# New stage order for the software-pipelined attention and routing couple loop, across the TensorE, VectorE and ScalarE streams

A Trainium2 kernel in raw Bass, reviewed for correctness before it was run.

## The reference

~~~python
import numpy as np
import jax
import jax.numpy as jnp
def _softmax(x, axis=-1):
    return jax.nn.softmax(x, axis=axis)
def _gelu(x):
    return jax.nn.gelu(x, approximate=True)
def _silu(x):
    return jax.nn.silu(x)
def _sigmoid(x):
    return jax.nn.sigmoid(x)
def _layernorm(x, axis=-1, eps=1e-05):
    m = jnp.mean(x, axis=axis, keepdims=True)
    v = jnp.var(x, axis=axis, keepdims=True)
    return (x - m) / jnp.sqrt(v + eps)
def _scatter_add(tgt, idx, src, axis=0):
    return tgt.at[idx].add(src)
def _segment_sum(src, seg, n):
    return jax.ops.segment_sum(src, seg, n)
kernel_name = 'mk_lm_tower_d1_tok_ids768_r4_1a2ed3'
def setup_inputs(seed: int=0):
    np.random.seed(seed)
    _w = jnp.asarray
    def _rec_inputs():
        import jax
        import jax.numpy as jnp
        _rk = jax.random.key(seed)
        x = jax.random.randint(jax.random.fold_in(_rk, 1), (16, 128), 0, 128, jnp.int32)
        mask_BS_i1_0 = jnp.where(jnp.ones((16, 128), dtype=bool), 1, 0).astype(jnp.int32)
        return (x, mask_BS_i1_0)
    x, mask_BS_i1_0 = _rec_inputs()
    def _L0_tok_setup():
        import jax, jax.numpy as jnp
        import numpy as np
        VOCAB = 8000
        D_MODEL = 192
        MAX_LEN = 128
        TYPE_VOCAB = 2
        PADDING_IDX = 1
        LN_EPS = 1e-12
        key = jax.random.key(seed)
        k1, k2, k3, k4, k5, k6 = jax.random.split(key, 6)
        B, S = (8, 1024)
        x = jax.random.randint(k1, (B, S), 0, MAX_LEN, dtype=jnp.int64)
        token_type_ids = jax.random.randint(k2, (B, S), 0, TYPE_VOCAB, dtype=jnp.int64)
        tok_table = jax.random.normal(k3, (VOCAB, D_MODEL), dtype=jnp.float32) * 0.02
        tok_table = tok_table.at[PADDING_IDX].set(0.0)
        pos_table = jax.random.normal(k4, (MAX_LEN, D_MODEL), dtype=jnp.float32) * 0.02
        type_table = jax.random.normal(k5, (TYPE_VOCAB, D_MODEL), dtype=jnp.float32) * 0.02
        gamma = jnp.ones((D_MODEL,), dtype=jnp.float32)
        beta = jnp.zeros((D_MODEL,), dtype=jnp.float32)
        return {'x': x, 'token_type_ids': token_type_ids, 'tok_table': tok_table, 'pos_table': pos_table, 'type_table': type_table, 'gamma': gamma, 'beta': beta}
    _L0_tok_all = _L0_tok_setup()
    _L0_tok_in = {k: v for k, v in _L0_tok_all.items() if k in ('tok_table', 'pos_table', 'type_table', 'gamma', 'beta')}
    del _L0_tok_all
    def _L0_attn_setup():
        import jax, jax.numpy as jnp
        import numpy as np
        import math
        B, L, DM = (4, 512, 192)
        H = 12
        FD = 16
        HD = DM // H
        EPS = 1e-12
        CHUNK = 128
        def taylor_exp(x):
            d = x.shape[-1]
            r2 = math.sqrt(2.0)
            rd = math.sqrt(float(d))
            rrd = math.sqrt(rd)
            x2 = (x[..., :, None] * x[..., None, :]).reshape(x.shape[:-1] + (d * d,)) / r2
            ones = jnp.ones(x.shape[:-1] + (1,), dtype=x.dtype)
            return jnp.concatenate([ones, x / rrd, x2 / rd], axis=-1)
        def linear_attn_causal(q, k, v, eps):
            b, h, l, D = q.shape
            e = v.shape[-1]
            n = l // CHUNK
            qc = q.reshape(b, h, n, CHUNK, D).transpose(2, 0, 1, 3, 4)
            kc = k.reshape(b, h, n, CHUNK, D).transpose(2, 0, 1, 3, 4)
            vc = v.reshape(b, h, n, CHUNK, e).transpose(2, 0, 1, 3, 4)
            mask = jnp.tril(jnp.ones((CHUNK, CHUNK), dtype=q.dtype))
            def step(carry, xs):
                S, s = carry
                qi, ki, vi = xs
                inner = jnp.einsum('bhcd,bhmd->bhcm', qi, ki) * mask
                num = jnp.einsum('bhcd,bhde->bhce', qi, S) + jnp.einsum('bhcm,bhme->bhce', inner, vi)
                den = jnp.einsum('bhcd,bhd->bhc', qi, s) + jnp.einsum('bhcd,bhcd->bhc', qi, jnp.cumsum(ki, axis=2))
                S = S + jnp.einsum('bhcd,bhce->bhde', ki, vi)
                s = s + ki.sum(axis=2)
                return ((S, s), num / (den + eps)[..., None])
            S0 = jnp.zeros((b, h, D, e), dtype=q.dtype)
            s0 = jnp.zeros((b, h, D), dtype=q.dtype)
            _, y = jax.lax.scan(step, (S0, s0), (qc, kc, vc))
            return y.transpose(1, 2, 0, 3, 4).reshape(b, h, l, e)
        key = jax.random.key(seed)
        k0, k1, k2, k3, k4 = jax.random.split(key, 5)
        hidden_states = jax.random.normal(k0, (B, L, DM), dtype=jnp.float32)
        scale = 1.0 / math.sqrt(DM)
        Wq = jax.random.normal(k1, (DM, H * FD), dtype=jnp.float32) * scale
        Wk = jax.random.normal(k2, (DM, H * FD), dtype=jnp.float32) * scale
        Wv = jax.random.normal(k3, (DM, H * HD), dtype=jnp.float32) * scale
        Wo = jax.random.normal(k4, (H * HD, DM), dtype=jnp.float32) * scale
        return {'hidden_states': hidden_states, 'Wq': Wq, 'Wk': Wk, 'Wv': Wv, 'Wo': Wo}
    _L0_attn_all = _L0_attn_setup()
    _L0_attn_in = {k: v for k, v in _L0_attn_all.items() if k in ('Wq', 'Wk', 'Wv', 'Wo')}
    del _L0_attn_all
    def _L0_ffn_setup():
        import jax, jax.numpy as jnp
        import numpy as np
        B, M, D = (32, 196, 192)
        N, P, H = (64, 1, 768)
        EPS = 1e-12
        def _l2norm(v, axis):
            n = jnp.sqrt(jnp.sum(v * v, axis=axis, keepdims=True))
            return v / jnp.maximum(n, EPS)
        key = jax.random.key(seed)
        ks = jax.random.split(key, 7)
        x = jax.random.normal(ks[0], (B, M, D), dtype=jnp.float32)
        phi = jax.random.normal(ks[1], (D, N, P), dtype=jnp.float32) * (1.0 / D ** 0.5)
        scale = jnp.ones((1,), dtype=jnp.float32)
        w1 = jax.random.normal(ks[2], (N, D, H), dtype=jnp.float32) * (1.0 / D ** 0.5)
        b1 = jnp.zeros((N, H), dtype=jnp.float32)
        w2 = jax.random.normal(ks[3], (N, H, D), dtype=jnp.float32) * (1.0 / H ** 0.5)
        b2 = jnp.zeros((N, D), dtype=jnp.float32)
        return {'x': x, 'phi': phi, 'scale': scale, 'w1': w1, 'b1': b1, 'w2': w2, 'b2': b2}
    _L0_ffn_all = _L0_ffn_setup()
    _L0_ffn_in = {k: v for k, v in _L0_ffn_all.items() if k in ('phi', 'scale', 'w1', 'b1', 'w2', 'b2')}
    del _L0_ffn_all
    return {'x': x, 'mask_BS_i1_0': mask_BS_i1_0, 'L0_tok_tok_table': _L0_tok_in['tok_table'], 'L0_tok_pos_table': _L0_tok_in['pos_table'], 'L0_tok_type_table': _L0_tok_in['type_table'], 'L0_tok_gamma': _L0_tok_in['gamma'], 'L0_tok_beta': _L0_tok_in['beta'], 'L0_attn_Wq': _L0_attn_in['Wq'], 'L0_attn_Wk': _L0_attn_in['Wk'], 'L0_attn_Wv': _L0_attn_in['Wv'], 'L0_attn_Wo': _L0_attn_in['Wo'], 'L0_ffn_phi': _L0_ffn_in['phi'], 'L0_ffn_scale': _L0_ffn_in['scale'], 'L0_ffn_w1': _L0_ffn_in['w1'], 'L0_ffn_b1': _L0_ffn_in['b1'], 'L0_ffn_w2': _L0_ffn_in['w2'], 'L0_ffn_b2': _L0_ffn_in['b2']}
def reference(x, mask_BS_i1_0, L0_tok_tok_table, L0_tok_pos_table, L0_tok_type_table, L0_tok_gamma, L0_tok_beta, L0_attn_Wq, L0_attn_Wk, L0_attn_Wv, L0_attn_Wo, L0_ffn_phi, L0_ffn_scale, L0_ffn_w1, L0_ffn_b1, L0_ffn_w2, L0_ffn_b2):
    import jax
    import jax.numpy as jnp
    def _L0_tok_ref(x, token_type_ids, tok_table, pos_table, type_table, gamma, beta):
        import jax, jax.numpy as jnp
        import numpy as np
        VOCAB = 8000
        D_MODEL = 192
        MAX_LEN = 128
        TYPE_VOCAB = 2
        PADDING_IDX = 1
        LN_EPS = 1e-12
        emb = tok_table[x] + pos_table[x] + type_table[token_type_ids]
        mean = jnp.mean(emb, axis=-1, keepdims=True)
        var = jnp.mean(jnp.square(emb - mean), axis=-1, keepdims=True)
        out = (emb - mean) * jax.lax.rsqrt(var + LN_EPS) * gamma + beta
        return out
    def _L0_attn_ref(hidden_states, Wq, Wk, Wv, Wo):
        import jax, jax.numpy as jnp
        import numpy as np
        import math
        B, L, DM = (4, 512, 192)
        H = 12
        FD = 16
        HD = DM // H
        EPS = 1e-12
        CHUNK = 128
        def taylor_exp(x):
            d = x.shape[-1]
            r2 = math.sqrt(2.0)
            rd = math.sqrt(float(d))
            rrd = math.sqrt(rd)
            x2 = (x[..., :, None] * x[..., None, :]).reshape(x.shape[:-1] + (d * d,)) / r2
            ones = jnp.ones(x.shape[:-1] + (1,), dtype=x.dtype)
            return jnp.concatenate([ones, x / rrd, x2 / rd], axis=-1)
        def linear_attn_causal(q, k, v, eps):
            b, h, l, D = q.shape
            e = v.shape[-1]
            n = l // CHUNK
            qc = q.reshape(b, h, n, CHUNK, D).transpose(2, 0, 1, 3, 4)
            kc = k.reshape(b, h, n, CHUNK, D).transpose(2, 0, 1, 3, 4)
            vc = v.reshape(b, h, n, CHUNK, e).transpose(2, 0, 1, 3, 4)
            mask = jnp.tril(jnp.ones((CHUNK, CHUNK), dtype=q.dtype))
            def step(carry, xs):
                S, s = carry
                qi, ki, vi = xs
                inner = jnp.einsum('bhcd,bhmd->bhcm', qi, ki) * mask
                num = jnp.einsum('bhcd,bhde->bhce', qi, S) + jnp.einsum('bhcm,bhme->bhce', inner, vi)
                den = jnp.einsum('bhcd,bhd->bhc', qi, s) + jnp.einsum('bhcd,bhcd->bhc', qi, jnp.cumsum(ki, axis=2))
                S = S + jnp.einsum('bhcd,bhce->bhde', ki, vi)
                s = s + ki.sum(axis=2)
                return ((S, s), num / (den + eps)[..., None])
            S0 = jnp.zeros((b, h, D, e), dtype=q.dtype)
            s0 = jnp.zeros((b, h, D), dtype=q.dtype)
            _, y = jax.lax.scan(step, (S0, s0), (qc, kc, vc))
            return y.transpose(1, 2, 0, 3, 4).reshape(b, h, l, e)
        b, l, _ = hidden_states.shape
        q = (hidden_states @ Wq).reshape(b, l, H, FD).transpose(0, 2, 1, 3)
        k = (hidden_states @ Wk).reshape(b, l, H, FD).transpose(0, 2, 1, 3)
        v = (hidden_states @ Wv).reshape(b, l, H, HD).transpose(0, 2, 1, 3)
        q = taylor_exp(q)
        k = taylor_exp(k)
        y = linear_attn_causal(q, k, v, EPS)
        y = y.transpose(0, 2, 1, 3).reshape(b, l, H * HD)
        return y @ Wo
    def _L0_ffn_ref(x, phi, scale, w1, b1, w2, b2):
        import jax, jax.numpy as jnp
        import numpy as np
        B, M, D = (32, 196, 192)
        N, P, H = (64, 1, 768)
        EPS = 1e-12
        def _l2norm(v, axis):
            n = jnp.sqrt(jnp.sum(v * v, axis=axis, keepdims=True))
            return v / jnp.maximum(n, EPS)
        xn = _l2norm(x, axis=2)
        phin = scale * _l2norm(phi, axis=0)
        logits = jnp.einsum('bmd,dnp->bmnp', xn, phin)
        d = jax.nn.softmax(logits, axis=1)
        b_, m_, n_, p_ = logits.shape
        c = jax.nn.softmax(logits.reshape(b_, m_, n_ * p_), axis=-1).reshape(b_, m_, n_, p_)
        xs = jnp.einsum('bmd,bmnp->bnpd', xn, d)
        h = jax.nn.gelu(jnp.einsum('bnpd,ndh->bnph', xs, w1) + b1[None, :, None, :], approximate=False)
        ys = jnp.einsum('bnph,nhd->bnpd', h, w2) + b2[None, :, None, :]
        y = jnp.einsum('bnpd,bmnp->bmd', ys, c)
        return y
    h = _L0_tok_ref(x, mask_BS_i1_0, L0_tok_tok_table, L0_tok_pos_table, L0_tok_type_table, L0_tok_gamma, L0_tok_beta)
    h = h + _L0_attn_ref(_layernorm(h, axis=-1), L0_attn_Wq, L0_attn_Wk, L0_attn_Wv, L0_attn_Wo)
    h = h + _L0_ffn_ref(_layernorm(h, axis=-1), L0_ffn_phi, L0_ffn_scale, L0_ffn_w1, L0_ffn_b1, L0_ffn_w2, L0_ffn_b2)
    return h
_drawn_inputs = setup_inputs
def setup_inputs(seed=0):
    import zlib
    import numpy as np
    out = dict(_drawn_inputs(seed))
    spreads = {'L0_tok_gamma': (1.0, 0.2),
     'L0_tok_beta': (0.0, 0.1),
     'L0_ffn_b1': (0.0, 0.8),
     'L0_ffn_b2': (0.0, 0.784)}
    factors = {'L0_ffn_phi': 8.0, 'L0_ffn_w1': 8.0, 'L0_ffn_w2': 8.0}
    for name, (base, spread) in spreads.items():
        noise = np.random.default_rng([zlib.crc32(name.encode()), seed]).standard_normal(out[name].shape)
        drawn = base * np.exp(spread * noise) if base else spread * noise
        out[name] = jnp.asarray(drawn.astype(out[name].dtype))
    for name, factor in factors.items():
        out[name] = (out[name] * factor).astype(out[name].dtype)
    return out
~~~

## The kernel before

This version passed the check below.

Parts that the change does not touch are left out, as marked.

~~~python
from contextlib import ExitStack
import concourse.bass as bass
from concourse import mybir
F32 = mybir.dt.float32
I32 = mybir.dt.int32
U32 = mybir.dt.uint32
ACT = mybir.ActivationFunctionType
ALU = mybir.AluOpType
AX = mybir.AxisListType
P = 128
B, S = 16, 128
D = 192
HD = D // 2
H, FD = 12, 16
HH = H // 2
NE, F = 64, 768
NC, J = 8, 2
NPAIR = NE // 2
G = 8
NG = NE // G
GP = G // 2
KT1 = 2 * D // P
KT2 = F // P
SLOTS = 2 * GP
W1C = KT1 * F
W2C = 2 * KT2 * D
SLOT = W1C + W2C
LATE = 7620
TABLES = (8000, 128, 2)
MAGIC = float(0x5F3759DF)
PROJECT = ["XT'", "QK0'", "QK1'", "V'"]
ORDER = ["S0", "S1", "XT'", "XN~", "PV0", "QK0'", "LT~", "YT0", "PV1", "QK1'", "LN~", "YN0", "DT~", "WO0", "YT1",
         "V'", "YN1", "XS~", "CT~", "WO1"]
def shared_uses(order):
    marked = [s for s in order if s[-1] in "'~"]
    return {s: (n % 2, n // 2) for n, s in enumerate(marked)}
def tower_kernel(nc, x, types, tok_table, pos_table, type_table, gamma, beta, wq, wk, wv, wo, phi, scale,
                 w1, b1, w2, b2, out):
    with ExitStack() as ctx:
        def sb(name, cols, parts=P):
            return ctx.enter_context(nc.sbuf_tensor(name, [parts, cols], F32))
        def sem(name):
            return ctx.enter_context(nc.semaphore(name))
        ring = sb("ring", SLOTS * SLOT)
        hidden = sb("hidden", B * D)[:, :].rearrange("p (b d) -> p b d", b=B)
        slots_t = sb("slots_t", KT1 * NPAIR * 32)[:, :].rearrange("p (k n c) -> p k n c", k=KT1, n=NPAIR)
        combine_t = sb("combine_t", B * S)[:, :].rearrange("p (b m) -> p b m", b=B)
        ident = sb("ident", P)[:, :]
        b1_t = sb("b1_t", KT2 * NE)[:, :].rearrange("p (t n) -> p t n", t=KT2)
        odd = sb("odd", 1)[:, :].bitcast(I32)
        late = sb("late", LATE)
        def carve(tensor, at, sizes):
            views = []
            for n in sizes:
                views.append(tensor[:, at:at + n])
                at += n
            return views, at
        (slot_out, h_sb, h_t, act_t, staged0, staged1, y_sb0, y_sb1), end = carve(
            late, 0, [B * D, F, F, F, KT1 * GP * 32, KT1 * GP * 32, D, D])
        assert end <= LATE
        slot_out = slot_out.rearrange("p (b d) -> p b d", b=B)
        h_sb = h_sb.rearrange("p (t c) -> p t c", t=KT2)
        h_t = h_t.rearrange("p (t e b) -> p t e b", t=KT2, e=G)
        act_t = act_t.rearrange("p (t r) -> p t r", t=KT2)
        staged = [s.rearrange("p (k n c) -> p k n c", k=KT1, n=GP) for s in (staged0, staged1)]
        y_sb = [y_sb0, y_sb1]
        def w1_slot(k):
            return ring[:, k * SLOT:k * SLOT + W1C].rearrange("p (k f) -> p k f", k=KT1)
        def w2_slot(k):
            return ring[:, k * SLOT + W1C:(k + 1) * SLOT].rearrange("p (e t d) -> p e t d", e=2, t=KT2)
        EARLY_SLOT = 6
# ... lines 72 to 74 left out
        (ids, phi_sq, phi_w, b1_sb), _ = carve(probs, 0, [6 * S, 2 * NE, 4 * NE, F])
        (emb, emb_sum, xa, v_aug, xn, yn, pv_sb, exp_d, log_t, disp, disp_t, log_c, exp_c, comb, w_qkv, w_o, mask,
         head_mask, phi_sb, phi_n, gam, bet, small, ones), end = carve(
            late, 0, [3 * J * D, J * D, J * D, J * H * 32, J * D, D, 3 * S, P, P, P, P, J * NE, J * NE, 2 * J * NE,
# ... lines 79 to 81 left out
        emb_sum = emb_sum.rearrange("p (j d) -> p j d", j=J)
        xa = xa.rearrange("p (j d) -> p j d", j=J)
        xa_t = xa_t.rearrange("p (c m) -> p c m", c=2)
        q_t = q_t.rearrange("p (c m) -> p c m", c=2)
# ... lines 86 to 100 left out
        psum = ctx.enter_context(nc.psum_tensor("psum", [P, 8, 512], F32))
        PV_BANK, Y_BANK, WO_BANK, SHARED_BANK = 3, 4, 5, 6
# ... lines 103 to 118 left out
        hidden_ready = sem("hidden_ready")
        xa_ready = sem("xa_ready")
        phi_squared = sem("phi_squared")
        phi_summed = sem("phi_summed")
# ... lines 123 to 166 left out
        y_dram = nc.dram_tensor("slot_outputs", [NE * B, D], F32, kind="Internal").ap()
        nexts, prevs = len(PROJECT), len([s for s in ORDER if "~" in s])
        both = (nexts + prevs) // 2
        before_loop = 2 * (nexts // 2)
        def shared(stage, c):
            mark_free = [s for s in ORDER if (runs_next(c) or "'" not in s) and (runs_prev(c) or "~" not in s)]
            bank, before = shared_uses(PROJECT if c is None else mark_free)[stage]
            if c is None:
                return bank, before
            if type(c) is int and c == 0:
                return bank, nexts // 2 + before
            if type(c) is int and c == NC:
                return bank, before_loop + both * (NC - 2) + prevs // 2 + before
            return bank, c * both + (before_loop - both + before)
        def runs_self(c):
            return type(c) is not int or c < NC
        def runs_next(c):
            return type(c) is not int or c < NC - 1
        def runs_embed(c):
            return type(c) is not int or c < NC - 2
        def runs_prev(c):
            return type(c) is not int or c > 0
        def couples(eng, body):
            body(0)
# ... lines 191 to 195 left out
        def runs(stage, c):
            if "'" in stage:
                return runs_next(c)
            return runs_prev(c) if "~" in stage else runs_self(c)
        def wait_free(eng, stage, c):
            bank, before = shared(stage, c)
            eng.wait_ge(shared_free[bank], before + 1)
        def first(i):
            return type(i) is int and i == 0
        def groups(eng, group):
            group(0, 0)
# ... lines 207 to 210 left out
        def apart(eng):
            eng.sem_inc(waits_apart, 1)
        def turn(pe, to, of, rows):
            return pe.transpose(to, of, ident[0:rows, 0:rows])
        block = ctx.enter_context(nc.Block())
        @block.sync
        def _(sp):
# ... lines 218 to 236 left out
            for slot in range(EARLY_SLOT + 1):
                sp.wait_ge(gathered, 16 * 3 * J * min(slot + 3, NC))
                load_w1(slot, w1_pairs[slot])
                if slot < EARLY_SLOT:
                    load_w2(slot, w2_pairs[slot])
            wait_free(sp, "CT~", NC)
            load_w1(SLOTS - 1, w1_pairs[SLOTS - 1])
            for slot in range(EARLY_SLOT, SLOTS):
                load_w2(slot, w2_pairs[slot])
            sp.dma_start(slot_out[NE:P], b2.unsqueeze(1).to_broadcast([NE, B, D])).then_inc(b2_loaded, 16)
            with sp.Fori(1, NG // 2) as i:
                for u in range(2):
                    sp.wait_ge(w1_used, 2 * i + (u - 1))
                    for slot in range(GP * u, GP * (u + 1)):
                        load_w1(slot, w1_pairs[bass.ds(i * SLOTS + slot, 1)].squeeze(0))
                    sp.wait_ge(w2_used, 2 * i + (u - 1))
                    for slot in range(GP * u, GP * (u + 1)):
                        load_w2(slot, w2_pairs[bass.ds(i * SLOTS + slot, 1)].squeeze(0))
            for i in range(2):
                sp.wait_ge(y_stored[i], 16 * (NG // 2))
            sp.dma_start(slot_out[0:NE], y_dram.rearrange("(n b) d -> n b d", b=B)).then_inc(y_loaded, 16)
            for c in range(NC):
                sp.wait_ge(added, J * (c + 1))
                sp.dma_start(out[J * c:J * (c + 1)].rearrange("b m d -> m b d"),
                             hidden[:, J * c:J * (c + 1), :]).then_inc(out_stored, 16)
            sp.wait_ge(out_stored, 16 * NC)
        @block.gpsimd
        def _(pool):
# ... lines 265 to 285 left out
            def gather(k):
                if not first(k):
                    pool.wait_ge(emb_summed, k)
                pool.tensor_copy(id_couple, id_all[:, :, bass.ds(k * J, J)]).then_inc(ids_staged, 1)
                pool.wait_ge(ids_staged, k + 1)
                apart(pool)
                for t, table in enumerate((tok_table, pos_table, type_table)):
                    for j in range(J):
                        pool.indirect_dma_start(
                            out=emb[:, t, j, :], out_offset=None, in_=table,
                            in_offset=bass.IndirectOffsetOnAxis(ap=id_couple[:, t, j:j + 1], axis=0),
                        ).then_inc(gathered, 16)
            def scale_shift(k):
                part = hidden[:, bass.ds(k * J, J), :]
                pool.wait_ge(emb_normed, k + 1)
                pool.tensor_tensor(part, part, gam.unsqueeze(1).to_broadcast([P, J, D]), ALU.mult)\
# ... lines 302 to 310 left out
            scale_shift(NC - 1)
            wait_free(pool, "XS~", NC)
            wait_free(pool, "CT~", NC)
            def stage(i, u):
                if not first(i):
                    pool.wait_ge(w1_used, 2 * i + (u - 1))
                pool.tensor_copy(staged[u], slots_t[:, :, bass.ds(i * SLOTS + GP * u, GP), :])\
                    .then_inc(slots_staged, 1)
            groups(pool, stage)
        @block.tensor
        def _(pe):
            pe.wait_ge(consts_ready, 7)
            def project(stage, c):
                bank, before = shared(stage, c)
                to = psum[:, SHARED_BANK + bank, :]
                if type(before) is not int or before > 0:
                    pe.wait_ge(shared_free[bank], before)
                if stage == "XT'":
                    pe.wait_ge(xa_ready, 1 if c is None else c + 2)
                    for half in range(2):
                        for j in range(J):
                            mm = turn(pe, to[0:HD, (half * J + j) * S:(half * J + j + 1) * S],
                                      xa[:, j, half * HD:(half + 1) * HD], P)
                elif stage[:2] == "QK":
                    wait_free(pe, "XT'", c)
                    for half in range(2):
                        at = int(stage[2]) * D + half * HD
                        for k in range(2):
                            mm = pe.matmul(to[0:HD, half * J * S:(half + 1) * J * S], w_qkv[0:HD, k, at:at + HD],
                                           xa_t[0:HD, k, :], start=(k == 0), stop=(k == 1))
                else:
                    for j in range(J):
                        for k in range(2):
# ... lines 344 to 391 left out
            def route(stage, c):
                bank, before = shared(stage, c)
                to = psum[:, SHARED_BANK + bank, :]
                pe.wait_ge(shared_free[bank], before)
                if stage == "XN~":
                    pe.wait_ge(xn_ready, c)
                    for half in range(2):
                        for j in range(J):
                            mm = turn(pe, to[0:HD, (half * J + j) * S:(half * J + j + 1) * S],
                                      xn[:, j, half * HD:(half + 1) * HD], P)
                elif stage == "LT~":
                    wait_free(pe, "XN~", c)
                    for j in range(J):
                        for k in range(2):
                            mm = pe.matmul(to[NE * j:NE * (j + 1), 0:S], phi_n2[0:HD, k, :],
                                           xn_t[0:HD, k, j * S:(j + 1) * S], start=(k == 0), stop=(k == 1),
                                           skip_group_check=True)
                elif stage == "LN~":
                    wait_free(pe, "LT~", c)
                    mm = turn(pe, to[:, 0:P], log_t, P)
                elif stage == "DT~":
                    pe.wait_ge(disp_ready, c)
                    mm = turn(pe, to[:, 0:P], disp, P)
                elif stage == "XS~":
                    wait_free(pe, "DT~", c)
                    for j in range(J):
                        even, oddn = disp_t[:, j, 0:NE:2], disp_t[:, j, 1:NE:2]
                        for rows, tile, lo, hi, rhs in ((slice(0, P), 0, 0, P, even), (slice(0, P), 1, D - P, D, oddn),
                                                        (slice(0, NE), 2, P, D, even), (slice(NE, P), 2, 0, D - P, oddn)):
                            at = (tile * J + j) * NPAIR
                            mm = pe.matmul(to[rows, at:at + NPAIR], xn[:, j, lo:hi], rhs,
                                           start=True, stop=True, skip_group_check=True)
                else:
                    pe.wait_ge(comb_ready, c)
                    for j in range(J):
# ... lines 427 to 429 left out
            def body(c):
                for stage in ORDER:
                    if not runs(stage, c):
                        continue
                    if "'" in stage:
                        project(stage, c)
                    elif "~" in stage:
                        route(stage, c)
                    else:
                        attend[stage[:-1]](c, int(stage[-1]))
            pe.wait_ge(ids_fixed, 1)
# ... lines 441 to 459 left out
            def group(i, u):
# ... lines 461 to 480 left out
                for t in range(KT2):
                    if t in (0, 4):
                        pe.wait_ge(act_ready, 2 * g + (1 if t == 0 else 2))
                    for k in range(GP):
                        mm = pe.matmul(psum[32 * k:32 * k + 32, 4, 0:2 * D], act_t[:, t, 32 * k:32 * k + 32],
# ... lines 486 to 497 left out
        def _(dve):
            BEFORE, BODY = 94, 32
# ... lines 500 to 515 left out
            EMB, ATT, ROU = 0, J, 2 * J
            stats = small[:, 60:96].rearrange("p (j s) -> p j s", s=6)
            mv = small[:, 96:108].rearrange("p (j s) -> p j s", s=2)
            vs, rs, tmp = small[:, 108:116], small[:, 116:124], small[:, 124:132]
            max_d, den_d, rec_d = small[:, 132:133], small[:, 133:134], small[:, 134:135]
            max_c, den_c, rec_c = small[:, 136:138], small[:, 138:140], small[:, 140:142]
            den_y, rec_y = small[:, 142:154], small[:, 154:166]
            def statistics(e, a, r):
                def bn(at, rows):
                    for j in range(J):
                        ins = dve.bn_stats(stats[:, at + j, :], rows(j))
                    return ins
                def row(k):
                    return lambda j: hidden[:, bass.ds(k * J + j, 1), :]
                if e is not None:
                    dve.wait_ge(gathered, 16 * 3 * J * (e + 1))
                    tick(dve.tensor_tensor(emb_sum, emb[:, 0], emb[:, 1], ALU.add))
                if a is not None:
                    dve.wait_ge(hidden_ready, a + 1)
                    apart(dve)
                    ins = bn(ATT, row(a))
                if e is not None:
                    settle()
                    dve.tensor_tensor(emb_sum, emb_sum, emb[:, 2], ALU.add).then_inc(emb_summed, 1)
                if r is not None:
                    dve.wait_ge(attended, J * (r + 1))
                    apart(dve)
                    ins = bn(ROU, row(r))
                if e is not None:
                    dve.wait_ge(emb_summed, e + 1)
                    apart(dve)
                    ins = bn(EMB, lambda j: emb_sum[:, j, :])
                step(ins)
                apart(dve)
                for at, k in ((ATT, a), (ROU, r), (EMB, e)):
                    if k is not None:
                        for j in range(J):
                            ins = dve.bn_aggr(mv[:, at + j, :], stats[:, at + j, :])
                step(ins)
                if e is not None:
                    tick(dve.tensor_scalar(vs[:, EMB:EMB + J], mv[:, EMB:EMB + J, 1], 1e-12, None, ALU.add))
                if a is not None:
                    tick(dve.tensor_scalar(vs[:, ATT:ATT + J], mv[:, ATT:ATT + J, 1], 1e-5, None, ALU.add))
                if r is not None:
                    tick(dve.tensor_scalar(vs[:, ROU:ROU + J], mv[:, ROU:ROU + J, 1], 1e-5, None, ALU.add))
                    tick(dve.tensor_scalar(vs[:, ROU + J:], mv[:, ROU:ROU + J, 1], float(D), None, ALU.mult))
                settle()
            def normalise(e, a, r):
                def rows(k, out, source, at, scale_by, ready):
                    if k is None:
                        return
                    for j in range(J):
                        ins = dve.tensor_scalar(out(j), source(j), mv[:, at + j, 0:1], scale_by(j),
                                                ALU.subtract, ALU.mult)
                    ins.then_inc(ready, 1)
                rsqrt(rs, vs, tmp)
                length, rstd_r, inverse = tmp[:, 0:J], rs[:, ROU:ROU + J], tmp[:, J:2 * J]
                if r is not None:
                    tick(dve.tensor_tensor(length, vs[:, ROU + J:], rs[:, ROU + J:], ALU.mult))
                rows(a, lambda j: xa[:, j:j + 1, :], lambda j: hidden[:, bass.ds(a * J + j, 1), :], ATT,
                     lambda j: rs[:, ATT + j:ATT + j + 1], xa_ready)
                if r is not None:
                    settle()
                    step(dve.tensor_tensor(length, length, rstd_r, ALU.mult))
                    step(dve.tensor_scalar(length, length, 1e-12, None, ALU.max))
                    tick(dve.reciprocal(inverse, length))
                    settle()
                    step(dve.tensor_tensor(rstd_r, rstd_r, inverse, ALU.mult))
                rows(r, lambda j: xn[:, j:j + 1, :], lambda j: hidden[:, bass.ds(r * J + j, 1), :], ROU,
                     lambda j: rs[:, ROU + j:ROU + j + 1], xn_ready)
                rows(e, lambda j: hidden[:, bass.ds(e * J + j, 1), :], lambda j: emb_sum[:, j:j + 1, :], EMB,
                     lambda j: rs[:, EMB + j:EMB + j + 1], emb_normed)
            def diagonal(c, j):
                b = c * J + j
                if j == 0:
                    dve.wait_ge(qk_copied, 2 * c + 1)
                for g in range(2):
                    if not first(b):
                        dve.wait_ge(scores_done, 4 * b - 2 + 2 * g)
                    dve.tensor_tensor(
                        q_diag[0:HD, g], q_t[0:HD, g, j * S:(j + 1) * S].unsqueeze(1).to_broadcast([HD, HH, S]),
                        head_mask[0:HD, :].unsqueeze(2).to_broadcast([HD, HH, S]), ALU.mult).then_inc(diag_ready, 1)
            def mask_scores(c, j):
                b = c * J + j
                for k in range(3):
                    part = probs[:, j, 4 * k:4 * k + 4, :]
                    dve.wait_ge(squared, 3 * b + (k + 1))
                    dve.scalar_tensor_tensor(out=part, in0=part, scalar=1.0,
                                             in1=mask.unsqueeze(1).to_broadcast([P, 4, S]),
                                             op0=ALU.add, op1=ALU.mult).then_inc(masked, 1)
            def normalise_y(c, j):
                dve.wait_ge(y_turned, c * J + (j + 1))
                heads = psum[:, Y_BANK, 0:3 * S].rearrange("p (h e) -> p h e", e=32)
                step(dve.tensor_scalar(den_y, heads[:, :, FD], 2e-12, None, ALU.add))
                step(dve.reciprocal(rec_y, den_y))
                dve.tensor_tensor(yn.rearrange("p (h e) -> p h e", e=FD), heads[:, :, 0:FD],
                                  rec_y.unsqueeze(2).to_broadcast([P, H, FD]), ALU.mult).then_inc(y_normed, 1)
            def add_attention(c, j):
                b = c * J + j
                dve.wait_ge(wo_done, b + 1)
                row = hidden[:, bass.ds(b, 1), :]
                dve.tensor_tensor(row, row, psum[:, WO_BANK, 0:D].unsqueeze(1), ALU.add).then_inc(attended, 1)
            def dispatch_max(c):
                bank, before = shared("LT~", c)
                dve.wait_ge(shared_full[bank], before + 1)
                dve.tensor_reduce(max_d, psum[:, SHARED_BANK + bank, 0:S], AX.X, ALU.max, negate=True)\
                    .then_inc(max_d_ready, 1)
            def dispatch_norm(c):
                dve.wait_ge(exp_d_ready, c)
                step(dve.reciprocal(rec_d, den_d))
                dve.tensor_scalar(disp, exp_d, rec_d, None, ALU.mult).then_inc(disp_ready, 1)
            def combine_max(c):
                bank, before = shared("LN~", c)
                dve.wait_ge(shared_full[bank], before + 1)
                logits = psum[:, SHARED_BANK + bank, 0:P].rearrange("p (j n) -> p j n", j=J)
                step(dve.tensor_reduce(max_c, logits, AX.X, ALU.max))
                step(dve.tensor_tensor(log_c, logits, max_c.unsqueeze(2).to_broadcast([P, J, NE]), ALU.subtract))
                dve.sem_inc(shared_free[bank], 1)
                dve.sem_inc(log_c_ready, 1)
            def combine_norm(c):
                dve.wait_ge(exp_c_ready, c)
                step(dve.tensor_reduce(den_c, exp_c, AX.X, ALU.add))
                step(dve.reciprocal(rec_c, den_c))
                dve.tensor_tensor(comb, exp_c.unsqueeze(2).to_broadcast([P, J, 2, NE]),
                                  rec_c.unsqueeze(2).unsqueeze(3).to_broadcast([P, J, 2, NE]), ALU.mult)\
                    .then_inc(comb_ready, 1)
            def body(c):
                if type(c) is not int:
                    assert done[0] == BEFORE, done[0]
                    base[0], done[0] = c * BODY + (BEFORE - BODY), 0
                here, prev = runs_self(c), runs_prev(c)
                those = (c + 2 if runs_embed(c) else None, c + 1 if runs_next(c) else None, c - 1 if prev else None)
                if here:
                    diagonal(c, 1)
                statistics(*those)
                if here:
                    mask_scores(c, 0)
                normalise(*those)
                if here:
                    mask_scores(c, 1)
                if prev:
                    dispatch_max(c)
                if here:
                    normalise_y(c, 0)
                if prev:
                    dispatch_norm(c)
                if runs_next(c):
                    diagonal(c + 1, 0)
                if prev:
                    combine_max(c)
                if here:
                    add_attention(c, 0)
                    normalise_y(c, 1)
                if prev:
                    combine_norm(c)
                if here:
                    add_attention(c, 1)
                if type(c) is not int:
                    assert done[0] == BODY, done[0]
                    base[0], done[0] = BEFORE + (NC - 3) * BODY, 0
            dve.memset(vs, 1.0).then_inc(vec_step, 1)
            done[0] += 1
            dve.wait_ge(ids_loaded, 32)
            raw = ids.bitcast(I32)
            step(dve.tensor_copy(ids_f[0:B, 0, :], raw[0:B, 0:S]))
            step(dve.tensor_copy(ids_f[0:B, 2, :], raw[0:B, S:2 * S]))
            step(dve.tensor_copy(ids_f[0:B, 1, :], ids_f[0:B, 0, :]))
            for t, n in enumerate(TABLES):
                f = ids_f[0:B, t, :]
                step(dve.tensor_scalar(ids_w[0:B, :], f, 0.0, float(n), ALU.is_lt, ALU.mult))
                step(dve.tensor_tensor(f, f, ids_w[0:B, :], ALU.add))
                step(dve.tensor_scalar(f, f, 0.0, float(n - 1), ALU.max, ALU.min))
            dve.sem_inc(ids_fixed, 1)
            dve.wait_ge(ids_turned, 1)
            dve.tensor_copy(small[:, 0:3 * B].bitcast(U32), psum[:, Y_BANK, 0:3 * B]).then_inc(ids_ready, 1)
            dve.wait_ge(consts_ready, 7)
            step(dve.tensor_scalar(odd, odd, 4, 1, ALU.logical_shift_right, ALU.bitwise_and))
            dve.wait_ge(phi_loaded, 32)
            dve.tensor_tensor(phi_sq[0:HD], phi_sb[0:HD], phi_sb[0:HD], ALU.mult).then_inc(phi_squared, 1)
            dve.wait_ge(phi_summed, 1)
            n2, r, t = (phi_w[0:HD, i * NE:(i + 1) * NE] for i in range(3))
            step(dve.tensor_copy(n2, psum[0:HD, WO_BANK, 0:NE]))
            rsqrt(r, n2, t)
            step(dve.tensor_tensor(t, n2, r, ALU.mult))
            step(dve.tensor_scalar(t, t, 1e-12, None, ALU.max))
            step(dve.reciprocal(r, t))
            step(dve.tensor_scalar(r, r, phi_w[0:HD, 3 * NE:3 * NE + 1], None, ALU.mult))
            dve.tensor_tensor(phi_n2[0:HD], phi_sb[0:HD], r.unsqueeze(1).to_broadcast([HD, 2, NE]), ALU.mult)\
                .then_inc(phi_ready, 1)
            dve.wait_ge(b1_turned, 1)
            dve.tensor_copy(b1_t, psum[:, PV_BANK, 0:KT2 * NE].rearrange("p (t n) -> p t n", t=KT2))\
                .then_inc(b1_ready, 1)
            for k in range(2):
                statistics(k, None, None)
                normalise(k, None, None)
                if k == 0:
                    statistics(None, 0, None)
                    normalise(None, 0, None)
            diagonal(0, 0)
            couples(dve, body)
            def group(i, u):
# ... lines 717 to 720 left out
                for part, (t0, t1) in enumerate(((0, 4), (4, KT2))):
                    dve.wait_ge(h_turned, 2 * g + (part + 1))
                    dve.tensor_tensor(
                        h_t[:, t0:t1], psum[:, 2 + part, 0:(t1 - t0) * P].rearrange("p (t e b) -> p t e b", e=G, b=B),
                        b1_t[:, t0:t1, bass.ds(g * G, G)].unsqueeze(3).to_broadcast([P, t1 - t0, G, B]),
                        ALU.add).then_inc(bias_added, 1)
                dve.wait_ge(y_low, g + 1)
# ... lines 728 to 731 left out
            for b in range(B):
                dve.wait_ge(combined, b + 1)
                dve.tensor_tensor(hidden[:, b, :], hidden[:, b, :], psum[:, b % 8, 0:D], ALU.add)\
                    .then_inc(added, 1)
        @block.scalar
        def _(act):
            def evacuate(stage, c):
                if c is not None and not runs(stage, c):
                    return
                bank, before = shared(stage, c)
                full = psum[:, SHARED_BANK + bank, :]
                act.wait_ge(shared_full[bank], before + 1)
                if stage == "XT'":
                    ins = act.copy(xa_t[0:HD], full[0:HD, :].rearrange("p (h m) -> p h m", h=2))
                elif stage[:2] == "QK":
                    n = int(stage[2])
                    act.copy((q_t, k_t)[n][0:HD], full[0:HD, :].rearrange("p (h m) -> p h m", h=2))\
                        .then_inc(qk_copied, 1)
                    act.wait_ge(qk_copied, n + 1 if c is None else 2 * (c + 1) + (n + 1))
                    act.sem_inc(shared_free[bank], 1)
                    return
                elif stage == "V'":
                    ins = act.copy(v_aug[:, :, :, 0:FD], full[:, 0:J * D].rearrange("p (j h e) -> p j h e", j=J, e=FD))
                elif stage == "XN~":
                    ins = act.copy(xn_t[0:HD], full[0:HD, :].rearrange("p (h m) -> p h m", h=2))
                elif stage == "DT~":
                    ins = act.copy(disp_t, full[:, 0:P].rearrange("p (j n) -> p j n", j=J))
                elif stage == "XS~":
                    part = full[:, 0:3 * J * NPAIR].rearrange("p (t j n) -> p t n j", t=3, j=J)
                    even, oddn = bass.ds(c * J - J, J), bass.ds(c * J + (B - J), J)
                    act.copy(slots_t[:, 0, :, even], part[:, 0])
                    act.copy(slots_t[:, 2, :, oddn], part[:, 1])
                    act.copy(slots_t[0:NE, 1, :, even], part[0:NE, 2])
                    ins = act.copy(slots_t[NE:P, 1, :, oddn], part[NE:P, 2])
                else:
                    ins = act.copy(combine_t[:, bass.ds(c * J - J, J), :],
                                   full[:, 0:J * S].rearrange("p (j m) -> p j m", j=J))
                ins.then_inc(shared_free[bank], 1)
            def square(c, j):
                b = c * J + j
                for k, ready in enumerate((1, 3, 4)):
                    act.wait_ge(scores_done, 4 * b + ready)
                    act.activation(probs[:, j, 4 * k:4 * k + 4, :],
                                   psum[:, k, :].rearrange("p (h m) -> p h m", h=4), ACT.Square,
                                   bias=1.0, scale=0.25).then_inc(squared, 1)
            def copy_pv(c, j):
                act.wait_ge(pv_done, c * J + (j + 1))
                act.copy(pv_sb, psum[:, PV_BANK, 0:3 * S]).then_inc(pv_copied, 1)
            def copy_yn(c, j):
                act.wait_ge(yn_turned, c * J + (j + 1))
                act.copy(yn_t[0:HD], psum[0:HD, Y_BANK, 0:2 * S].rearrange("p (c m) -> p c m", c=2))\
                    .then_inc(yn_copied, 1)
            def dispatch_exp(c):
                if not runs_prev(c):
                    return
                bank, before = shared("LT~", c)
                logits = psum[:, SHARED_BANK + bank, 0:S]
                act.wait_ge(max_d_ready, c)
                act.activation(exp_d, logits, ACT.Exp, bias=max_d, accum_out=den_d).then_inc(exp_d_ready, 1)
                act.copy(log_t, logits).then_inc(shared_free[bank], 1)
            def combine_exp(c):
                if runs_prev(c):
                    act.wait_ge(log_c_ready, c)
                    act.activation(exp_c, log_c, ACT.Exp).then_inc(exp_c_ready, 1)
            def body(c):
                here = runs_self(c)
                if here:
                    square(c, 0)
                    square(c, 1)
                evacuate("XT'", c)
                evacuate("XN~", c)
                if here:
                    copy_pv(c, 0)
                evacuate("QK0'", c)
                dispatch_exp(c)
                if here:
                    copy_pv(c, 1)
                evacuate("QK1'", c)
                if here:
                    copy_yn(c, 0)
                evacuate("DT~", c)
                combine_exp(c)
                evacuate("V'", c)
                if here:
                    copy_yn(c, 1)
                evacuate("XS~", c)
                evacuate("CT~", c)
            max_d, den_d = small[:, 132:133], small[:, 133:134]
            act.wait_ge(consts_ready, 7)
            for stage in PROJECT:
                evacuate(stage, None)
            couples(act, body)
            def group(i, u):
                g = 2 * i + u
                act.wait_ge(w1_used, g + 1)
                act.copy(h_sb[:, :, 0:P // 2].rearrange("p t c -> p c t"),
                         psum[:, 0, 0:F // 2].rearrange("p (c t) -> p c t", t=KT2)).then_inc(h_copied, 1)
                for part, (t0, t1) in enumerate(((0, 4), (4, KT2))):
                    act.wait_ge(bias_added, 2 * g + (part + 1))
                    act.activation(act_t[:, t0:t1, :], h_t[:, t0:t1].rearrange("p t e b -> p t (e b)"), ACT.Gelu)\
                        .then_inc(act_ready, 1)
                act.wait_ge(w2_used, g + 1)
                if not first(i):
                    act.wait_ge(y_stored[u], 16 * i)
                act.copy(y_sb[u], psum[:, 4, 0:D]).then_inc(y_low, 1)
                act.wait_ge(y_ready, g + 1)
                act.dma_start(y_dram[bass.ds(g * P, P), :], y_sb[u]).then_inc(y_stored[u], 16)
            groups(act, group)
_INS = ['x', 'mask_BS_i1_0', 'L0_tok_tok_table', 'L0_tok_pos_table', 'L0_tok_type_table', 'L0_tok_gamma',
        'L0_tok_beta', 'L0_attn_Wq', 'L0_attn_Wk', 'L0_attn_Wv', 'L0_attn_Wo', 'L0_ffn_phi', 'L0_ffn_scale',
        'L0_ffn_w1', 'L0_ffn_b1', 'L0_ffn_w2', 'L0_ffn_b2']
_OUT = ((16, 128, 192), 'float32')
def kernel(**inputs):
    import numpy as _np
    import concourse.bacc as _bacc
    from concourse import mybir as _mybir
    from concourse.bass_utils import run_bass_kernel_spmd as _run
    nc = _bacc.Bacc("TRN2", target_bir_lowering=False, num_devices=1)
    arrays, args = {}, []
    for name in _INS:
        a = _np.ascontiguousarray(inputs[name])
        arrays[f"in_{name}_dram"] = a
        args.append(nc.dram_tensor(f"in_{name}_dram", a.shape, _mybir.dt.from_np(a.dtype), kind="ExternalInput").ap())
    shape, dtype = _OUT
    args.append(nc.dram_tensor("out_0_dram", shape, _mybir.dt.from_np(_np.dtype(dtype)), kind="ExternalOutput").ap())
    tower_kernel(nc, *args)
# ... lines 858 to 860 left out
~~~

## The change

The loop over batch couples overlaps one couple's attention with the next couple's projections (marked `'`) and the previous couple's expert routing (marked `~`). The change reorders `ORDER` so that the attention chain and the routing chain lead and the projections fill the gaps, with `QK1'`, `CT~` and `V'` at the tail. The VectorE and ScalarE bodies follow the same order. `normalise` now produces `xn` before `xa`, with a `between` hook that masks the first scores in the middle.

~~~diff
--- before.py
+++ after.py
@@ -28,10 +28,10 @@
 LATE = 7620
 TABLES = (8000, 128, 2)
 MAGIC = float(0x5F3759DF)
 PROJECT = ["XT'", "QK0'", "QK1'", "V'"]
-ORDER = ["S0", "S1", "XT'", "XN~", "PV0", "QK0'", "LT~", "YT0", "PV1", "QK1'", "LN~", "YN0", "DT~", "WO0", "YT1",
-         "V'", "YN1", "XS~", "CT~", "WO1"]
+ORDER = ["S0", "S1", "PV0", "XN~", "YT0", "LT~", "PV1", "YN0", "XT'", "LN~", "WO0", "YT1", "QK0'", "DT~", "YN1",
+         "XS~", "WO1", "QK1'", "CT~", "V'"]
 def shared_uses(order):
     marked = [s for s in order if s[-1] in "'~"]
     return {s: (n % 2, n // 2) for n, s in enumerate(marked)}
 def tower_kernel(nc, x, types, tok_table, pos_table, type_table, gamma, beta, wq, wk, wv, wo, phi, scale,
@@ -559,9 +559,9 @@
                 if r is not None:
                     tick(dve.tensor_scalar(vs[:, ROU:ROU + J], mv[:, ROU:ROU + J, 1], 1e-5, None, ALU.add))
                     tick(dve.tensor_scalar(vs[:, ROU + J:], mv[:, ROU:ROU + J, 1], float(D), None, ALU.mult))
                 settle()
-            def normalise(e, a, r):
+            def normalise(e, a, r, between=lambda: None):
                 def rows(k, out, source, at, scale_by, ready):
                     if k is None:
                         return
                     for j in range(J):
@@ -571,19 +571,19 @@
                 rsqrt(rs, vs, tmp)
                 length, rstd_r, inverse = tmp[:, 0:J], rs[:, ROU:ROU + J], tmp[:, J:2 * J]
                 if r is not None:
                     tick(dve.tensor_tensor(length, vs[:, ROU + J:], rs[:, ROU + J:], ALU.mult))
-                rows(a, lambda j: xa[:, j:j + 1, :], lambda j: hidden[:, bass.ds(a * J + j, 1), :], ATT,
-                     lambda j: rs[:, ATT + j:ATT + j + 1], xa_ready)
-                if r is not None:
                     settle()
                     step(dve.tensor_tensor(length, length, rstd_r, ALU.mult))
                     step(dve.tensor_scalar(length, length, 1e-12, None, ALU.max))
                     tick(dve.reciprocal(inverse, length))
                     settle()
                     step(dve.tensor_tensor(rstd_r, rstd_r, inverse, ALU.mult))
                 rows(r, lambda j: xn[:, j:j + 1, :], lambda j: hidden[:, bass.ds(r * J + j, 1), :], ROU,
                      lambda j: rs[:, ROU + j:ROU + j + 1], xn_ready)
+                between()
+                rows(a, lambda j: xa[:, j:j + 1, :], lambda j: hidden[:, bass.ds(a * J + j, 1), :], ATT,
+                     lambda j: rs[:, ATT + j:ATT + j + 1], xa_ready)
                 rows(e, lambda j: hidden[:, bass.ds(e * J + j, 1), :], lambda j: emb_sum[:, j:j + 1, :], EMB,
                      lambda j: rs[:, EMB + j:EMB + j + 1], emb_normed)
             def diagonal(c, j):
                 b = c * J + j
@@ -644,29 +644,26 @@
                     assert done[0] == BEFORE, done[0]
                     base[0], done[0] = c * BODY + (BEFORE - BODY), 0
                 here, prev = runs_self(c), runs_prev(c)
                 those = (c + 2 if runs_embed(c) else None, c + 1 if runs_next(c) else None, c - 1 if prev else None)
+                statistics(*those)
                 if here:
                     diagonal(c, 1)
-                statistics(*those)
-                if here:
-                    mask_scores(c, 0)
-                normalise(*those)
+                normalise(*those, between=lambda: mask_scores(c, 0) if here else None)
                 if here:
                     mask_scores(c, 1)
                 if prev:
                     dispatch_max(c)
                 if here:
                     normalise_y(c, 0)
                 if prev:
                     dispatch_norm(c)
-                if runs_next(c):
-                    diagonal(c + 1, 0)
-                if prev:
                     combine_max(c)
                 if here:
                     add_attention(c, 0)
                     normalise_y(c, 1)
+                if runs_next(c):
+                    diagonal(c + 1, 0)
                 if prev:
                     combine_norm(c)
                 if here:
                     add_attention(c, 1)
@@ -797,26 +794,24 @@
                 here = runs_self(c)
                 if here:
                     square(c, 0)
                     square(c, 1)
-                evacuate("XT'", c)
+                    copy_pv(c, 0)
                 evacuate("XN~", c)
-                if here:
-                    copy_pv(c, 0)
-                evacuate("QK0'", c)
                 dispatch_exp(c)
                 if here:
                     copy_pv(c, 1)
-                evacuate("QK1'", c)
-                if here:
                     copy_yn(c, 0)
+                evacuate("XT'", c)
+                combine_exp(c)
+                evacuate("QK0'", c)
                 evacuate("DT~", c)
-                combine_exp(c)
-                evacuate("V'", c)
                 if here:
                     copy_yn(c, 1)
                 evacuate("XS~", c)
+                evacuate("QK1'", c)
                 evacuate("CT~", c)
+                evacuate("V'", c)
             max_d, den_d = small[:, 132:133], small[:, 133:134]
             act.wait_ge(consts_ready, 7)
             for stage in PROJECT:
                 evacuate(stage, None)
~~~

## The check

The check is the build for the chip, then a run in the instruction-level simulator with its race detector on. The run must end, and the outputs must be finite and agree with the reference within bounds. The ways it can end:

A. it passes
B. a data race: two accesses to the same memory (SBUF, PSUM or DRAM) that nothing orders, a PSUM bank conflict among them
C. a semaphore race: a wait that different increments can meet, or an increment or clear that is not ordered with a wait and can change what the wait sees
D. deadlock or hang: instructions wait on each other for ever, whether the build finds the cycle, the simulator stops, or the run times out
E. NaN or inf turns up in an output or on the way
F. wrong values: finite, but they differ from the reference by more than the check allows
G. a read of memory that was never written or still holds another tile's data, or an access out of bounds
H. the build refuses the kernel: no space, an operand or instruction that the hardware rules do not allow, or a check of the builder such as low-precision accumulation
I. the chip stops the program with an error

## The review, before the run

**Shared PSUM banks.** `shared_uses` alternates the marked stages over two banks.
- In the full body, bank 0 takes XN~, XT', QK0', XS~, CT~. Bank 1 takes LT~, LN~, DT~, QK1', V'. That is five each, which matches `both` = 5.
- For c=0, XT' and QK1' use bank 0 and QK0' and V' use bank 1, starting at 2 and ending at 4. This equals `before_loop`.
- Couple 6 starts at 29 and ends at 34, couple 7 starts at 34, and couple 8 starts at 37.
- The order among `~` stages alone and among `'` stages alone is unchanged, so the edge couples keep their old mapping.
- Each use waits for the previous use of its bank to be freed. The mixed increments of `shared_free` (VectorE for LN~, ScalarE for the rest) are therefore serialised.

**Deadlock, full body.** ScalarE evacuates XN~, LT~, XT', QK0', DT~, XS~, QK1', CT~, V', which is TensorE's order. VectorE frees LN~.
- `statistics` needs only the pool and earlier VectorE work.
- `diagonal(c, 1)` needs S0, and S1 needs that diagonal.
- PV0 needs `mask_scores(c, 0)`. XN~ needs `xn`, which is now written earlier.
- `dispatch_max` needs LT~, which precedes PV1 on TensorE.
- `combine_max` needs LN~, which needs `log_t` from `dispatch_exp`. `combine_exp` precedes `evacuate("QK0'", c)`, and LN~ precedes QK0' on TensorE.
- `diagonal(c + 1, 0)` waits for QK0' and precedes `combine_norm`. CT~ comes later still, so nothing closes a cycle.
- Couples 0, 7 and 8 with stages removed also run through.

**Buffers whose old ordering went through WO1.** QK1', CT~ and V' now follow WO1, so `wo_done` no longer covers them.
- `comb`: `combine_norm(c+1)` waits for `exp_c_ready`. ScalarE signals that after `evacuate("CT~", c)` in its own stream, so CT~ has finished reading.
- `xa_t`: the next XT' copy follows `evacuate("V'", c)` on ScalarE.
- `v_aug`: the V' copy precedes the next `square` on ScalarE, then `squared`, `masked` and PV0. The Trainium skill's PSUM page describes the ScalarE queue as strict FIFO. The initial PROJECT pass offers the same chain from V' to PV0.
- `k_t`: S0 of the next couple follows QK1' closely, and its wait is not shown. QK1' increments `qk_copied`, while VectorE waits only for odd counts, so the even count points to a TensorE wait. S0 of couple 0 already needed one after PROJECT. This place deserves the least trust.

**Other reuse.**
- `xn`: XS~ still precedes WO1, and `add_attention(c, 1)` precedes the next write.
- `xa`: `diagonal(c+1, 0)` waits for QK0', hence XT' is done, before the next body writes `xa`.
- `q_t`: the QK0' copy follows `square(c, 1)`, hence S1, hence `diagonal(c, 1)`.
- `q_diag`: `scores_done` at `4 * b - 2 + 2 * g` is unchanged, and the diagonals keep their relative order.
- `pv_sb` and PV_BANK: YT0 still precedes PV1.
- Y_BANK and `yn_t`: WO0 still precedes YT1 and YN1, and WO1 precedes the next YT0.
- WO_BANK: YN1 waits for `normalise_y(c, 1)`, which VectorE issues after `add_attention(c, 0)`.
- `log_c`, `exp_c`, `exp_d`, `disp` and `log_t` keep their producer and consumer waits.

**VectorE step counts.** The two `if r is not None` blocks merge with the same ticks and settles, and no `step` is added or lost. `BEFORE` = 94 and `BODY` = 32 still hold. The Trainium skill's VectorE page warns that same-engine read-after-write needs a wait. `settle()` follows the `length` tick, and the final `step` covers `rstd_r` before `rows(r, ...)`. `rows(a, ...)` reads `rs` and `mv`, both already settled.

**Hook and signals.** `between` runs also when `a` is None (c=7) and does nothing at c=8. The `xa_ready` and `xn_ready` counts are unchanged.

**Numerics, shapes, build.** Every instruction keeps its operands and only positions, bank numbers and the counts in the waits on the shared banks move. The matmul start flags are unchanged. The back-to-back wait after `statistics` has the same form as before.

Chances: A 87%, B 5%, C 2%, D 3%, E 0.5%, F 1%, G 0.5%, H 0.7%, I 0.3%.

Forecast: A.

## The result

The version failed with a data race.

~~~text
RaceCondition: Single-core race (core 0)
WRITE(late) without proper synchronization with prior op READ(late) which is DVE instruction #91, but this WRITE is only synchronized with DVE instructions through #90.
Prior Instruction I-1440 : DVE TensorScalarPtr wait:S[vec_step]>=74 out=[dt.float32@hidden_set+384:[[3072, 128], [1, 192]]] in=[dt.float32@late_set+1152:[[7620, 128], [1, 192]], dt.float32@late_set+7078:[[7620, 128], [1, 1]], dt.float32@late_set+7098:[[7620, 128], [1, 1]]] op0=AluOpType.subtract reverse0=False op1=AluOpType.mult reverse1=False apply_transpose=False is_tensor_scalar_addr=False is_scalar_tensor_tensor=False is_tensor_tensor_scan=False negate_second_output=False 
Current Instruction I-1446 : DVE TensorTensor wait:S[gathered]>=288 out=[dt.float32@late_set+1152:[[7620, 128], [1, 384]]] in=[dt.float32@late_set:[[7620, 128], [1, 384]], dt.float32@late_set+384:[[7620, 128], [1, 384]]] op=AluOpType.add  update:S[vec_step]++1
~~~

## The repair

A later version passed the same check. Against the failing version:

~~~diff
--- before.py
+++ after.py
@@ -521,18 +521,21 @@
             max_c, den_c, rec_c = small[:, 136:138], small[:, 138:140], small[:, 140:142]
             den_y, rec_y = small[:, 142:154], small[:, 154:166]
             def statistics(e, a, r):
                 def bn(at, rows):
                     for j in range(J):
                         ins = dve.bn_stats(stats[:, at + j, :], rows(j))
                     return ins
                 def row(k):
                     return lambda j: hidden[:, bass.ds(k * J + j, 1), :]
+                for k, done_rows in ((e, emb_normed), (a, xa_ready), (r, xn_ready)):
+                    if k is not None and not first(k):
+                        dve.wait_ge(done_rows, k)
                 if e is not None:
                     dve.wait_ge(gathered, 16 * 3 * J * (e + 1))
                     tick(dve.tensor_tensor(emb_sum, emb[:, 0], emb[:, 1], ALU.add))
                 if a is not None:
                     dve.wait_ge(hidden_ready, a + 1)
                     apart(dve)
                     ins = bn(ATT, row(a))
                 if e is not None:
                     settle()
@@ -639,18 +642,22 @@
                 dve.tensor_tensor(comb, exp_c.unsqueeze(2).to_broadcast([P, J, 2, NE]),
                                   rec_c.unsqueeze(2).unsqueeze(3).to_broadcast([P, J, 2, NE]), ALU.mult)\
                     .then_inc(comb_ready, 1)
             def body(c):
                 if type(c) is not int:
                     assert done[0] == BEFORE, done[0]
                     base[0], done[0] = c * BODY + (BEFORE - BODY), 0
                 here, prev = runs_self(c), runs_prev(c)
                 those = (c + 2 if runs_embed(c) else None, c + 1 if runs_next(c) else None, c - 1 if prev else None)
+                if not runs_embed(c):
+                    dve.wait_ge(emb_normed, NC)
+                if not runs_next(c):
+                    dve.wait_ge(xa_ready, NC)
                 statistics(*those)
                 if here:
                     diagonal(c, 1)
                 normalise(*those, between=lambda: mask_scores(c, 0) if here else None)
                 if here:
                     mask_scores(c, 1)
                 if prev:
                     dispatch_max(c)
                 if here:
@@ -702,18 +709,19 @@
             dve.wait_ge(b1_turned, 1)
             dve.tensor_copy(b1_t, psum[:, PV_BANK, 0:KT2 * NE].rearrange("p (t n) -> p t n", t=KT2))\
                 .then_inc(b1_ready, 1)
             for k in range(2):
                 statistics(k, None, None)
                 normalise(k, None, None)
                 if k == 0:
                     statistics(None, 0, None)
                     normalise(None, 0, None)
+                    dve.wait_ge(xa_ready, 1)
             diagonal(0, 0)
             couples(dve, body)
             def group(i, u):
                 g = 2 * i + u
                 dve.wait_ge(w1_used, g + 1)
                 dve.tensor_copy(h_sb[:, :, P // 2:P].rearrange("p t c -> p c t"),
                                 psum[:, 1, 0:F // 2].rearrange("p (c t) -> p c t", t=KT2)).then_inc(h_copied, 1)
                 for part, (t0, t1) in enumerate(((0, 4), (4, KT2))):
                     dve.wait_ge(h_turned, 2 * g + (part + 1))
~~~

## Which parts matter

Each of these was run through the same check:

- only the part of the repair at lines 530 to 530 (from `if e is not None:`) of the failing version: passed the check
- only the part of the repair at lines 648 to 648 (from `statistics(*those)`) of the failing version: failed with a data race, as before
- only the part of the repair at lines 711 to 711 (from `diagonal(0, 0)`) of the failing version: failed with a data race, as before

## Why

The write in the message is the first VectorE instruction of `body(0)`. The reads it collides with are the last prologue instructions that use `emb_sum`.

**Addresses.** `late` begins with `emb`, 3·J·D = 1152 columns, so `late_set+1152` is `emb_sum`, J·D = 384 columns wide.

I-1440 writes `hidden_set+384`, which is row 384/192 = 2. With `k * J + j` that gives k = 1, j = 0. It is the first instruction of `rows(e, ...)` in the prologue call `normalise(1, None, None)`.

I-1446 waits for `gathered` at 288 = 16·3·2·3, so e = 2. It is `tick(dve.tensor_tensor(emb_sum, emb[:, 0], emb[:, 1], ALU.add))` in the `statistics` call of `body(0)`.

**What I-1446 knows.** I-1440 is VectorE instruction #91 and waits for `vec_step>=74`. That fits "through #90": the instruction just before it would be the last of `rsqrt`, whose body is left out. After #91 come its j = 1 partner and `diagonal(0, 0)`, and none of these is followed by a `step`.

The waits in between reach back no further:
- `qk_copied` at 1 descends from `xa_ready` at 1, signalled before the k = 1 pass.
- `gathered` at 288 descends, through the gather's `pool.wait_ge(emb_summed, k)`, from the second `emb_summed`, which `statistics(1, ...)` signalled before #91. The message shows that it carries nothing later.
- `hidden_ready` stands below the add.

**Why the old order passed.** There `diagonal(c, 1)` stood above `statistics`. In `body(0)` it waits for `scores_done` at 2 and 4. Those scores read what `diagonal(0, 0)` wrote, and that comes after #91 and #92. So the wait brought back proof that both reads had finished. The change put `statistics(*those)` first and removed that accidental ordering.

For `emb_sum`, only this boundary is bare. In later trips `normalise_y` and `combine_norm`, with their `step` calls, stand between `rows(e, ...)` and the next `statistics`. In the prologue, the steps of `statistics(None, 0, None)` stand between the k = 0 rows and the k = 1 add.

**The repair.** The part at line 530 passes alone. In `body(0)` it makes VectorE wait for `emb_normed` at 2 before the add. That count arrives from the j = 1 instruction of `rows(e, ...)` for k = 1, the last reader. This is a true completion order, so it cures the race rather than hiding it. The waits cannot hang: at `statistics(e, a, r)` the rows for 0 to e−1, a−1 and r−1 have been issued, which gives exactly e, a and r increments.

The other two parts fail alone with the race as before. The waits at line 648 emit nothing in `body(0)`, where `runs_embed` and `runs_next` both hold. The wait at line 711 asks for `xa_ready` at 1, which is signalled before #91 exists. Neither has to do with this fault.

The loop was not run entry by entry. By the arithmetic its `e` entry alone should be enough (not run). The reordered `ORDER`, the ScalarE order and the `between` hook need no repair: with them unchanged, line 530 alone passes.

## On a chip

Harm on the chip looks unlikely but is not excluded. The Trainium skill's PSUM page calls the VectorE queue strict FIFO, and by the code the j = 1 row and two `diagonal` products are issued between the j = 0 read and the write, so the write would have to land before reads issued three and four instructions earlier had been made. Its VectorE page reports stale data for a same-engine read-after-write and gives no measurement of a later instruction's write over an earlier one's read.

## The review in hindsight

The review missed the fault. Its "Other reuse" list covers `xn`, `xa`, `q_t`, `q_diag` and more, but never `emb_sum`, the first buffer that the moved `statistics` writes.

The sentence "`statistics` needs only the pool and earlier VectorE work" is right as a statement about deadlock. What is missing is the matching question for races: what `statistics` overwrites, and which wait shows that the earlier readers have finished.

The review also cited the rule on same-engine read-after-write, but applied it only to the operands inside `normalise`. "`BEFORE` = 94 and `BODY` = 32 still hold" checks how many steps there are, not whether one stands between `rows(e, ...)` and the next add.

Most of it was in the printed code; the order of the pool's calls, which decides what `gathered` carries, is left out. The prologue ends with `normalise(k, None, None)` for k = 1, then `diagonal(0, 0)`, then `body(0)`. The diff lifts `statistics(*those)` above `diagonal(c, 1)`, whose `scores_done` wait was the only one there that reached past those rows.

The suspicion about `k_t` was harmless: the repair leaves it alone and the check passes.

## What to carry to other kernels

When a block moves ahead of another on the same engine, list the waits of the block it now precedes. A wait on another engine may have been the only proof that this engine's own earlier reads had finished. Check each write of the moved block against the last earlier reader of the same bytes at every boundary, above all from prologue to first trip, where fewer steps can stand between than from trip to trip. The race checker here does not accept program order on VectorE as an order between a read and a later overwrite.
